# A change to a kernel

A Trainium2 kernel in raw Bass. Each change is traced through the code before it is run; then its result is given, and at the end why.

## The inputs

The reference program's inputs, by name, type and shape:

~~~text
L0_attn_x: float32 [2, 1024, 128]
L0_attn_norm_w: float32 [128]
L0_attn_Wq: float32 [128, 128]
L0_attn_Wk: float32 [128, 128]
L0_attn_Wv: float32 [128, 128]
L0_attn_Wbeta: float32 [8, 128]
L0_attn_bbeta: float32 [8]
L0_attn_Wig: float32 [8, 128]
L0_attn_big: float32 [8]
L0_attn_Wog: float32 [8, 128]
L0_attn_bog: float32 [8]
L0_attn_Wout: float32 [128, 128]
L0_attn_bout: float32 [128]
L0_ffn_wqkv: float32 [2, 128, 1536]
L0_ffn_q_scale: float32 [2, 64]
L0_ffn_k_scale: float32 [2, 64]
L0_ffn_wo: float32 [2, 512, 128]
L0_ffn_ln_g: float32 [2, 128]
L0_ffn_ln_b: float32 [2, 128]
L0_ffn_w1: float32 [2, 128, 682]
L0_ffn_b1: float32 [2, 682]
L0_ffn_w2: float32 [2, 341, 128]
L0_ffn_b2: float32 [2, 128]
L1_attn_wq: float32 [128, 128]
L1_attn_bq: float32 [128]
L1_attn_wk: float32 [128, 128]
L1_attn_bk: float32 [128]
L1_attn_wv: float32 [128, 128]
L1_attn_bv: float32 [128]
L1_attn_wo: float32 [128, 128]
L1_attn_bo: float32 [128]
L1_ffn_w1_w: float32 [512, 128]
L1_ffn_w1_s: float32 [512]
L1_ffn_w2_w: float32 [512, 128]
L1_ffn_w2_s: float32 [512]
L1_ffn_h1_w: float32 [512, 512]
L1_ffn_h1_s: float32 [512]
L1_ffn_h2_w: float32 [512, 512]
L1_ffn_h2_s: float32 [512]
L1_ffn_w3_w: float32 [128, 512]
L1_ffn_w3_s: float32 [128]
L2_attn_gamma: float32 [128]
L2_attn_beta: float32 [128]
L2_attn_W_qkv: float32 [384, 128]
L2_attn_W_out: float32 [128, 128]
L2_ffn_w_gate: float32 [352, 128]
L2_ffn_w_up: float32 [352, 128]
L2_ffn_w_down: float32 [128, 352]
L3_attn_Wq: float32 [128, 128]
L3_attn_Wk: float32 [128, 128]
L3_attn_Wv: float32 [128, 128]
L3_attn_Wo: float32 [128, 128]
L3_attn_Wb: float32 [16, 128]
L3_attn_Wfd: float32 [16, 128]
L3_attn_bfd: float32 [16]
L3_attn_Wsd: float32 [16, 128]
L3_attn_bsd: float32 [16]
L3_attn_Wg: float32 [128, 128]
L3_ffn_w1_w: float32 [512, 128]
L3_ffn_w1_s: float32 [512]
L3_ffn_w2_w: float32 [512, 128]
L3_ffn_w2_s: float32 [512]
L3_ffn_h1_w: float32 [512, 512]
L3_ffn_h1_s: float32 [512]
L3_ffn_h2_w: float32 [512, 512]
L3_ffn_h2_s: float32 [512]
L3_ffn_w3_w: float32 [128, 512]
L3_ffn_w3_s: float32 [128]
~~~

## The kernel

This version passes the check below. Parts that the changes do not touch are left out, as marked.

~~~python
from contextlib import ExitStack
import concourse.bass as bass
from concourse import mybir
ALU = mybir.AluOpType
ACT = mybir.ActivationFunctionType
AX = mybir.AxisListType
F32 = mybir.dt.float32
BF16 = mybir.dt.bfloat16
P = 128
BATCH, SEQ = 2, 1024
TOKENS = BATCH * SEQ
TILES = TOKENS // P
SEQ_TILES = SEQ // P
# ... lines 14 to 17 left out
LA_HEADS, LA_DIM, LA_WIN = 8, 64, 64
LA_INNER = LA_HEADS * LA_DIM
GLU_HID = 341
GLU_PARTS = [(m * P, min(P, GLU_HID - m * P)) for m in range(-(-GLU_HID // P))]
# ... lines 22 to 24 left out
FA_HEADS, FA_DIM = 16, 8
WA_WIN = 32
# ... lines 27 to 57 left out
MASKS = [("ident", P), ("local", TILES * P), ("causal", P), ("band_q", SEQ_TILES * BAND), ("band_k", BAND)]
# ... lines 59 to 61 left out
LAYOUTS = {"L0_ffn": L0_FFN, "L0_attn": L0_ATTN, "L1_ffn": TERNARY, "L1_attn": L1_ATTN, "L2_ffn": L2_FFN,
           "L2_attn": L2_ATTN, "L3_ffn": TERNARY, "L3_attn": L3_ATTN}
def columns(layout):
    at, out = 0, {}
# ... lines 66 to 71 left out
        self.handle, self.done = handle, 0
    def at(self, n):
        return self.handle, self.done + n
class Steps:
    def __init__(self, engine, tally, per_turn=0, turn=None):
        self.engine, self.tally, self.per_turn, self.made = engine, tally, per_turn, 0
# ... lines 78 to 85 left out
class Core:
    def __init__(self, nc, ctx):
# ... lines 88 to 92 left out
        self.ident = sb("ident", [P, P])
        self.masks = sb("masks", [P, sum(n for _, n in MASKS)], BF16)
# ... lines 95 to 100 left out
        self.psum = ctx.enter_context(nc.psum_tensor("psum", [P, 8, BANK], F32))
        self.mask_at = columns(MASKS)
# ... lines 103 to 109 left out
    def mask(self, name):
        at, n = self.mask_at[name]
        return self.masks[:, at:at + n]
# ... lines 113 to 124 left out
        for step, at in order:
# ... lines 126 to 135 left out
def normalise_block(core, source, out, eps, evacuate=None, rms=False, only_transpose=False):
    nc, psum = core.nc, core.psum
    HALF = TILES // 2
# ... lines 139 to 141 left out
    with nc.Block() as block:
        if not only_transpose:
            @block.vector
            def _(dve):
                link = Steps(dve, chain)
                for h in range(2):
                    tiles = range(h * HALF, (h + 1) * HALF)
                    half = slice(h * HALF, (h + 1) * HALF)
                    for i in tiles:
                        last = nc.vector.bn_stats(core.stats[:, i, :], source[:, i, :])
# ... lines 152 to 163 left out
                for h in range(2):
                    need(dve, done_pow, h + 1)
                    for i in range(h * HALF, (h + 1) * HALF):
                        if rms:
                            nc.vector.tensor_scalar(out[:, i, :], source[:, i, :], core.rstd[:, i:i + 1], None,
                                                    ALU.mult).then_inc(normed.handle, 1)
                        else:
                            nc.vector.tensor_scalar(out[:, i, :], source[:, i, :], core.moments[:, i, 0:1],
                                                    core.rstd[:, i:i + 1], ALU.subtract, ALU.mult).then_inc(normed.handle, 1)
            @block.gpsimd
            def _(pool):
                for h in range(2):
                    half = slice(h * HALF, (h + 1) * HALF)
# ... lines 177 to 184 left out
        def _(pe):
            if evacuate is None:
                return
            for g in range(CHUNKS):
                if g >= 2:
                    need(pe, taken, g - 1)
                for j in range(PER_CHUNK):
                    if not only_transpose:
                        need(pe, normed, PER_CHUNK * g + j + 1)
                    last = nc.tensor.transpose(psum[:, g % 2, j * P:(j + 1) * P], out[:, PER_CHUNK * g + j, :], core.ident[:])
# ... lines 195 to 212 left out
class ChunkNorm:
    NAMES = ("half_stats", "moments", "spread_ready", "rstd_ready", "tile_normalised", "bank_transposed", "bank_evacuated")
    def __init__(self, core, source, out, eps, names=NAMES, begun=0, behind=0):
        self.core, self.source, self.out, self.eps = core, source, out, eps
        self.begun, self.behind = begun, behind
# ... lines 218 to 221 left out
    def span(self, c):
        return slice(c * PER_CHUNK, (c + 1) * PER_CHUNK)
    def dve_stats(self, dve, c):
        if c < self.begun:
            return
        core, nc = self.core, self.core.nc
        for i in self.tiles(c):
            last = nc.vector.bn_stats(core.stats[:, i, :], self.source[:, i, :])
        last.then_inc(self.counted.handle, 1)
        dve.wait_ge(*self.counted.at(self.behind + c + 1))
# ... lines 232 to 234 left out
        dve.wait_ge(*self.merged.at(self.behind + c + 1))
        nc.vector.tensor_scalar(core.spread[:, self.span(c)], core.moments[:, self.span(c), 1], self.eps, None,
                                ALU.add).then_inc(self.spread_ready.handle, 1)
    def pool_root(self, pool, c):
        if c < self.begun:
            return
        core, nc = self.core, self.core.nc
        pool.wait_ge(*self.spread_ready.at(self.behind + c + 1))
        nc.gpsimd.tensor_tensor(core.rstd[:, self.span(c)], core.spread[:, self.span(c)], core.minus_half[:, self.span(c)],
                                ALU.pow).then_inc(self.rstd_ready.handle, 1)
    def dve_normalise(self, dve, c):
        if c < self.begun:
            return
        core, nc = self.core, self.core.nc
        dve.wait_ge(*self.rstd_ready.at(self.behind + c + 1))
        for i in self.tiles(c):
            last = nc.vector.tensor_scalar(self.out[:, i, :], self.source[:, i, :], core.moments[:, i, 0:1], core.rstd[:, i:i + 1],
                                           ALU.subtract, ALU.mult)
        last.then_inc(self.normed.handle, 1)
    def pe_turn(self, pe, c, bank):
        if c < self.begun:
            return
        core, nc = self.core, self.core.nc
        pe.wait_ge(*self.normed.at(self.behind + c + 1))
        if c >= 2:
            pe.wait_ge(*self.taken.at(self.behind + c - 1))
        for j, i in enumerate(self.tiles(c)):
            last = nc.tensor.transpose(bank[:, j * P:(j + 1) * P], self.out[:, i, :], core.ident[:])
        last.then_inc(self.turned.handle, 1)
    def act_take(self, act, c, bank):
        if c < self.begun:
            return
        core, nc = self.core, self.core.nc
        act.wait_ge(*self.turned.at(self.behind + c + 1))
# ... lines 269 to 272 left out
def tokens_product(core, weights, take, offset=0):
    nc, psum, zt = core.nc, core.psum, core.zt
    made, taken, chain = core.sem("tokens_product"), core.sem("tokens_product_taken"), core.sem("vector_chain")
    width = weights.shape[1]
    per = BANK // width if BANK % width == 0 else 2
# ... lines 278 to 300 left out
def add_to_x(core, bias=None, also=None):
    nc, x = core.nc, core.x
    def take(g, got, link):
        tiles = slice(g * PER_CHUNK, (g + 1) * PER_CHUNK)
        if bias is not None:
            link(nc.vector.tensor_tensor(x[:, tiles, :], x[:, tiles, :], bias.unsqueeze(1).to_broadcast([P, PER_CHUNK, P]), ALU.add))
# ... lines 307 to 311 left out
    nc, psum, zt = core.nc, core.psum, core.zt
# ... lines 313 to 359 left out
def ternary_ffn(core, area, four_bit=False, ending=False, ahead=False):
    nc, psum, x, zt = core.nc, core.psum, core.x, core.zt
# ... lines 362 to 364 left out
    M = TF_PARTS
    HIDS = M * CHUNKS
    norm = ChunkNorm(core, x, core.y, 1e-5)
    following = ChunkNorm(core, x, core.y, 1e-5, behind=CHUNKS)
    early = NEXT_CHUNKS if ahead else 0
    with ExitStack() as ctx:
# ... lines 371 to 385 left out
        def pe_hidden(pe, step, c):
            name, source = (("h1", ha), ("h2", hb))[step]
# ... lines 388 to 391 left out
            for m in range(M):
# ... lines 393 to 395 left out
                for k in range(M):
                    last = nc.tensor.matmul(psum[:, 4 + n % 2, :], w(name)[:, k * TF_HID + m * P:k * TF_HID + (m + 1) * P],
                                            source[:, c, k, :], start=(k == 0), stop=(k == M - 1))
# ... lines 399 to 427 left out
        def dve_add(dve, c):
# ... lines 429 to 432 left out
            nc.vector.tensor_tensor(scaled[:], down_bank(c).rearrange("p (j n) -> p j n", j=PER_CHUNK),
                                    w("s3").unsqueeze(1).to_broadcast([P, PER_CHUNK, P]), ALU.mult).then_inc(scaled_up.handle, 1)
# ... lines 435 to 517 left out
    ternary_ffn(core, area, ahead=True)
def last_ternary_ffn(core, area):
    ternary_ffn(core, area, ending=True)
def ternary_ffn_and_four_bit_weights(core, area):
    ternary_ffn(core, area, four_bit=True)
def first_l0_ffn(core, area):
    l0_ffn(core, area, opening=True)
def l0_ffn(core, area, opening=False):
    nc, psum, x, y, zt = core.nc, core.psum, core.x, core.y, core.zt
    w = core.weights(area, L0_FFN)
    H, D, W = LA_HEADS, LA_DIM, LA_WIN
# ... lines 529 to 532 left out
        core.sem(n) for n in (
            "qk_product", "v_product", "squared", "square_sums", "safe_square_sums", "norm_logs", "norm_guesses", "refined", "norms",
            "rotary_products", "rotary_sums", "rotated", "qk_turned", "last_keys_moved", "qk_evacuated", "scores", "tops", "shifted_scores", "probs",
            "probs_turned", "probs_evacuated", "v_evacuated", "values", "sums_inverted", "values_normed", "values_turned", "values_evacuated",
            "out_product", "added", "tables", "cleared"))
# ... lines 538 to 542 left out
    M, HALF = len(GLU_PARTS), P // 2
    UPS = M * CHUNKS
    first_cleared, qkv_weights, tables_there, stream_there, masks_there, weights_there = (core.sem(n) for n in (
# ... lines 546 to 549 left out
    with ExitStack() as ctx:
        sb = lambda name, shape, dt=F32: ctx.enter_context(nc.sbuf_tensor(core.fresh(name), shape, dt))
        direct = sb("direct", [P, 2, SEQ_TILES, D])
        cross = sb("cross", [P, 2, SEQ_TILES, D])
# ... lines 554 to 560 left out
        k_t = sb("k_t", [P, K, 3, W])
# ... lines 562 to 568 left out
        moved = sb("moved_halves", [P, TILES, HALF])
# ... lines 570 to 576 left out
        qk_banks, v_bank, score_banks, prob_banks, out_bank = psum[:, 0:2, :], psum[:, 2, :], psum[:, 3:5, :], psum[:, 5:7, :], psum[:, 7, :]
# ... lines 578 to 585 left out
        def turn_banks(n):
            return score_banks if n == 0 else qk_banks
        def pair(u):
            return (score_banks, prob_banks)[u % 2]
# ... lines 590 to 645 left out
                pe.wait_ge(*next_taken.at(3))
            nc.tensor.matmul(v_bank, zt[:, 64 + n * P:64 + (n + 1) * P], w(f"wqkv{l}")[:, 2 * LA_INNER:], start=True, stop=True).then_inc(v_made.handle, 1)
        def pe_turn_qk(pe, l, n):
            if not inside(n):
                return
            g = l * TILES + n
            pe.wait_ge(*rotated.at(g + 1))
            if n:
                pe.wait_ge(*products.at(l * TILES + min(n + 2, TILES)))
            elif l:
                pe.wait_ge(*gated.at(l * UPS))
            for s in range(2):
                for k in range(K):
                    last = nc.tensor.transpose(turn_banks(n)[:, s, k * P:(k + 1) * P],
                                               qk[:, s * H + 2 * k:s * H + 2 * k + 2, :], core.ident[:])
            last.then_inc(qk_turned.handle, 1)
        def pe_scores(pe, l, n):
            if not inside(n):
                return
            g = l * TILES + n
# ... lines 666 to 675 stand in the diff
                        rows = slice(D * s, D * s + D)
                        last = nc.tensor.matmul(score_banks[a * W:(a + 1) * W, s, h * P:(h + 1) * P], q_t[rows, h, a * W:(a + 1) * W],
                                                k_t[rows, h, 0:3 - (1 - a):1 + a, :], start=False, stop=True, skip_group_check=True)
            last.then_inc(scores.handle, 1)
        def pe_turn_p(pe, l, n):
            if not inside(n):
                return
            g = l * TILES + n
            pe.wait_ge(*probs.at(g + 1))
            if g:
                pe.wait_ge(*o_ready.at(g))
            if l and n == 0:
                pe.wait_ge(*gated.at(l * UPS))
            for h in range(H):
                last = nc.tensor.transpose(heads_of(prob_banks)[:, h, :], prob[:, h, :], core.ident[:])
            last.then_inc(p_turned.handle, 1)
        def pe_values(pe, l, n):
            if not inside(n):
                return
            g = l * TILES + n
            pe.wait_ge(*v_taken.at(g + 1))
            pe.wait_ge(*p_taken.at(g + 1))
            for head in range(H):
                for a in range(2):
                    last = nc.tensor.matmul(value_sums(head)[a * W:(a + 1) * W, :], prob_t[:, slot(head), a * W:(a + 1) * W],
                                            v[:, g % 3, a, head, :], start=True, stop=True, skip_group_check=True)
            last.then_inc(values.handle, 1)
        def pe_turn_o(pe, l, n):
# ... lines 704 to 711 left out
            for k in range(K):
                last = nc.tensor.transpose(out_bank[:, k * P:(k + 1) * P], o[:, 2 * k:2 * k + 2, :], core.ident[:])
# ... lines 714 to 770 left out
        def act_take_v(act, l, n):
# ... lines 772 to 781 left out
            nc.scalar.copy(v[0:W, p, 0, :, 0:D], made[0:W])
            nc.scalar.copy(v[W:P, after, 0, :, 0:D], made[W:P]).then_inc(v_taken.handle, 1)
# ... lines 784 to 800 left out
        def dve_rotary(dve, l, n):
# ... lines 802 to 811 left out
            t = n % SEQ_TILES
            nc.vector.tensor_tensor(turn_a[:].rearrange("p (s h) d -> p s h d", s=2), qk_banks.rearrange("p s (h d) -> p s h d", d=D),
                                    direct[:, :, t:t + 1, :].to_broadcast([P, 2, H, D]), ALU.mult)
            for s in range(2):
                partner = qk_banks[:, s, :].rearrange("p (h a d) -> p h a d", h=H, a=2)[:, :, ::-1, :]
                last = nc.vector.tensor_tensor(turn_b[:, s * H:(s + 1) * H, :].rearrange("p h (a d) -> p h a d", a=2), partner,
                                               cross[:, s, t:t + 1, :].to_broadcast([P, H, D]).rearrange("p h (a d) -> p h a d", a=2),
                                               ALU.mult)
            last.then_inc(products.handle, 1)
        def dve_norm_qk(dve, l, n):
# ... lines 822 to 828 left out
            nc.vector.tensor_tensor(qk[:], turn_a[:], norm[:, g % 2].unsqueeze(2).to_broadcast([P, 2 * H, D]), ALU.mult).then_inc(rotated.handle, 1)
        def dve_shift(dve, l, n):
# ... lines 831 to 834 left out
            nc.vector.tensor_reduce(top[:], heads_of(score_banks), AX.X, ALU.max).then_inc(tops.handle, 1)
# ... lines 836 to 838 left out
            nc.vector.tensor_tensor(shifted_scores[:], heads_of(score_banks), top[:].unsqueeze(2).to_broadcast([P, H, P]),
                                    ALU.subtract).then_inc(shifted_s.handle, 1)
        def dve_norm_values(dve, l, n):
# ... lines 842 to 851 left out
            nc.vector.tensor_tensor(o[:].rearrange("p (b h) d -> p b h d", b=2), got[:, :, :, 0:D],
                                    inverse.unsqueeze(3).to_broadcast([P, 2, H // 2, D]), ALU.mult).then_inc(o_ready.handle, 1)
# ... lines 854 to 859 left out
        def dve_tables(dve, l):
            for s, (name, scale) in enumerate((("q", f"qs{l}"), ("k", f"ks{l}"))):
                learned = w(scale).rearrange("p (a d) -> p a d", a=2)
                nc.vector.tensor_tensor(direct[:, s], w("c" + name).rearrange("p (t d) -> p t d", d=D),
                                        w(scale).unsqueeze(1).to_broadcast([P, SEQ_TILES, D]), ALU.mult).then_inc(tables.handle, 1)
                for a in range(2):
                    half = slice(a * D // 2, (a + 1) * D // 2)
                    nc.vector.tensor_tensor(cross[:, s, :, half], w("s" + name).rearrange("p (t d) -> p t d", d=D)[:, :, half],
                                            learned[:, 1 - a, :].unsqueeze(1).to_broadcast([P, SEQ_TILES, D // 2]),
# ... lines 869 to 871 left out
        def sp_shift(sp, l, c):
# ... lines 873 to 875 left out
            sp.dma_start(moved[1:P, at:end, :], y[0:P - 1, at:end, HALF:P]).then_inc(done, 16)
            sp.dma_start(moved[0:1, at + fresh:end, :], y[P - 1:P, at - 1 + fresh:end - 1, HALF:P]).then_inc(done, 16)
            shifted_chunk(sp, l, c)
        def dve_stats(dve, l, c):
# ... lines 880 to 885 left out
            for j in range(PER_CHUNK):
                nc.vector.bn_stats(stats[:, j, 0, :], y[:, c * PER_CHUNK + j, 0:HALF])
# ... lines 888 to 899 left out
        def dve_normalise(dve, l, c):
# ... lines 901 to 904 left out
            for j in range(PER_CHUNK):
                mean, scale = moments[:, c % 2, j, 0:1], rstd[:, c % 2, j:j + 1]
                nc.vector.tensor_scalar(tokens[:, c % 2, j, 0:HALF], y[:, c * PER_CHUNK + j, 0:HALF], mean, scale, ALU.subtract, ALU.mult)
                last = nc.vector.tensor_scalar(tokens[:, c % 2, j, HALF:P], moved[:, c * PER_CHUNK + j, :], mean, scale,
                                               ALU.subtract, ALU.mult)
            last.then_inc(normed.handle, 1)
        def pe_turn_tokens(pe, l, c):
# ... lines 912 to 919 left out
            for j in range(PER_CHUNK):
                last = nc.tensor.transpose(token_bank(c)[:, j * P:(j + 1) * P], tokens[:, c % 2, j, :], core.ident[:])
# ... lines 922 to 926 left out
        def pe_up(pe, l, c, m):
            u, (at, rows) = c * M + m, GLU_PARTS[m]
# ... lines 929 to 935 left out
            for part in range(2):
                last = nc.tensor.matmul(pair(u)[0:rows, part, :], w(f"w1{l}")[:, part * GLU_HID + at:part * GLU_HID + at + rows],
                                        ht[:, c * CHUNK:(c + 1) * CHUNK], start=True, stop=True)
            last.then_inc(up.handle, 1)
        def act_gelu(act, l, c, m):
            u, rows = c * M + m, GLU_PARTS[m][1]
# ... lines 942 to 944 left out
            nc.scalar.activation(gate[0:rows, u % 2, :], pair(u)[0:rows, 1, :], ACT.Gelu,
                                 bias=w(f"b1g{l}")[0:rows, m:m + 1]).then_inc(gelus.handle, 1)
        def dve_gate(dve, l, c, m):
            u, rows = c * M + m, GLU_PARTS[m][1]
# ... lines 949 to 951 left out
            nc.vector.scalar_tensor_tensor(out=hidden[0:rows, c % 2, m, :], in0=pair(u)[0:rows, 0, :],
                                           scalar=w(f"b1a{l}")[0:rows, m:m + 1], in1=gate[0:rows, u % 2, :],
                                           op0=ALU.add, op1=ALU.mult).then_inc(gated.handle, 1)
        def pe_down(pe, l, c):
# ... lines 956 to 967 left out
            for j in range(PER_CHUNK):
                for m, (at, rows) in enumerate(GLU_PARTS):
                    last = nc.tensor.matmul(down_bank(c)[:, j * P:(j + 1) * P], hidden[0:rows, c % 2, m, j * P:(j + 1) * P],
                                            w2[0:rows, m * P:(m + 1) * P], start=(m == 0), stop=(m == M - 1))
            last.then_inc(low.handle, 1)
        def dve_feed(dve, l, c):
            q, tiles = l * CHUNKS + c, slice(c * PER_CHUNK, (c + 1) * PER_CHUNK)
# ... lines 975 to 977 left out
            nc.vector.tensor_tensor(out_sum[:], down_bank(c).rearrange("p (j n) -> p j n", j=PER_CHUNK),
                                    w(f"b2{l}").unsqueeze(1).to_broadcast([P, PER_CHUNK, P]), ALU.add).then_inc(biased.handle, 1)
            dve.wait_ge(*biased.at(q + 1))
            nc.vector.tensor_tensor(y[:, tiles, :], out_sum[:], y[:, tiles, :], ALU.add).then_inc(fed.handle, 1)
        def dve_residual(dve, c):
            tiles = slice(c * PER_CHUNK, (c + 1) * PER_CHUNK)
# ... lines 984 to 986 left out
        def pe_turn_stream(pe, c):
# ... lines 988 to 994 left out
            for j in range(PER_CHUNK):
                last = nc.tensor.transpose(stream_bank(c)[:, j * P:(j + 1) * P], y[:, c * PER_CHUNK + j, :], core.ident[:])
            last.then_inc(next_turned.handle, 1)
        def act_take_stream(act, c):
# ... lines 999 to 1001 left out
            nc.scalar.copy(zt[0:HALF, at:at + CHUNK], bank[0:HALF, :])
            nc.scalar.copy(zt[HALF:P, at + 1:at + 1 + n], bank[HALF:P, 0:n]).then_inc(next_taken.handle, 1)
        def act_take_first(act, c):
# ... lines 1005 to 1009 left out
            nc.scalar.copy(zt[0:HALF, at:at + CHUNK], bank[0:HALF, :])
            nc.scalar.copy(zt[HALF:P, at + 1:at + 1 + n], bank[HALF:P, 0:n]).then_inc(first.taken.handle, 1)
        def act_table(number):
            nc.scalar.add_instruction(mybir.InstLoadActFuncSet(
                name=nc.get_next_instruction_name(), act_func_set_id=number, engine=mybir.EngineType.Activation, ins=[], outs=[]))
        with nc.Block() as block:
            @block.sync
            def _(sp):
                if opening:
                    held = core.areas[area]
                    sp.dma_start(held[:, L0_FIRST:L0_SECOND], core.blobs["L0_ffn"][:, L0_FIRST:L0_SECOND]).then_inc(tables_there.handle, 16)
                    for c in range(1, CHUNKS):
                        load_stream(core, sp, c, stream_there)
                    sp.dma_start(held[:, L0_SECOND:], core.blobs["L0_ffn"][:, L0_SECOND:]).then_inc(weights_there.handle, 16)
                    sp.dma_start(core.areas[1 - area][:, 0:core.blobs["L0_attn"].shape[1]], core.blobs["L0_attn"]
                                 ).then_inc(core.sem("weights_b_arrived").handle, 16)
                for l in range(2):
                    for c in range(CHUNKS):
                        sp_shift(sp, l, c)
            @block.gpsimd
            def _(pool):
                for b in range(BATCH):
                    nc.gpsimd.memset(zt[HALF:P, 64 + b * SEQ:65 + b * SEQ], 0.0).then_inc(first_cleared.handle, 1)
# ... lines 1033 to 1039 stand in the diff
                nc.gpsimd.memset(moved[0:1, 0:TILES:SEQ_TILES, :], 0.0).then_inc(cleared.handle, 1)
                pool.wait_ge(*cleared.at(3))
                for l in range(2):
                    for n in range(TILES):
                        pool_rotary_sum(pool, l, n)
                        pool_norm(pool, l, n)
                        if l == 0 and n == 0:
                            first.pool_root(pool, 1)
                            first.pool_root(pool, 2)
                        if l == 0 and n == 2:
                            first.pool_root(pool, 3)
                    for c in range(CHUNKS):
                        pool_root(pool, l, c)
            @block.tensor
            def _(pe):
                for l in range(2):
                    if l == 0:
                        first.pe_turn(pe, 0, psum[:, first_bank[0], :])
                        pe.wait_ge(*qkv_weights.at(16))
                        pe.wait_ge(*first.taken.at(1))
                        pe_qk(pe, l, 0)
# ... lines 1061 to 1067 stand in the diff
                            pe.wait_ge(*first.taken.at((n + 2) // PER_CHUNK + 1))
                        pe_qk(pe, l, n + 2)
                        if l == 0 and n == 0:
                            first.pe_turn(pe, 1, psum[:, first_bank[1], :])
                            first.pe_turn(pe, 2, psum[:, first_bank[2], :])
                        if l == 0 and n == 1:
                            pe.wait_ge(*first.taken.at(3))
                        pe_turn_p(pe, l, n - 1)
                        if l == 0 and n == 3:
                            pe.wait_ge(*weights_there.at(0))
                        pe_out(pe, l, n - 3)
                        if n:
                            pe_scores(pe, l, n)
                        pe_values(pe, l, n - 1)
                        if l == 0 and n == 2:
                            pe.wait_ge(*first.taken.at(CHUNKS))
                        pe_turn_o(pe, l, n - 2)
                        pe_turn_qk(pe, l, n + 1)
                        if l == 0 and n == 1:
# ... lines 1087 to 1303 left out
def normalise_twice(core, source, out, eps, eps_after, evacuate, once=None, on_pool=None, on_vector=None, on_sync=None):
    nc, psum = core.nc, core.psum
    HALF = TILES // 2
# ... lines 1307 to 1309 left out
    halves = [slice(h * HALF, (h + 1) * HALF) for h in range(2)]
    with ExitStack() as ctx:
        after, rstd_after = (ctx.enter_context(nc.sbuf_tensor(core.fresh(n), [P, TILES], F32)) for n in ("spread_after", "rstd_after"))
        with nc.Block() as block:
            @block.vector
            def _(dve):
                link = Steps(dve, chain)
                for h in range(2):
                    for i in range(h * HALF, (h + 1) * HALF):
                        last = nc.vector.bn_stats(core.stats[:, i, :], source[:, i, :])
                    link(last)
                    for i in range(h * HALF, (h + 1) * HALF):
# ... lines 1322 to 1327 left out
                for h, half in enumerate(halves):
# ... lines 1329 to 1332 left out
                    if once is not None:
                        for i in range(h * HALF, (h + 1) * HALF):
                            last = nc.vector.tensor_scalar(once[:, i, :], source[:, i, :], core.moments[:, i, 0:1], core.rstd[:, i:i + 1],
                                                           ALU.subtract, ALU.mult)
                        link(last)
                for h, half in enumerate(halves):
                    dve.wait_ge(*pow_after.at(h + 1))
                    link(nc.vector.tensor_tensor(core.rstd[:, half], core.rstd[:, half], rstd_after[:, half], ALU.mult))
                    for i in range(h * HALF, (h + 1) * HALF):
                        nc.vector.tensor_scalar(out[:, i, :], source[:, i, :], core.moments[:, i, 0:1], core.rstd[:, i:i + 1],
# ... lines 1343 to 1361 left out
            def _(pe):
                for g in range(CHUNKS):
                    if g >= 2:
                        pe.wait_ge(*taken.at(g - 1))
                    for j in range(PER_CHUNK):
                        pe.wait_ge(*normed.at(PER_CHUNK * g + j + 1))
                        last = nc.tensor.transpose(psum[:, g % 2, j * P:(j + 1) * P], out[:, PER_CHUNK * g + j, :], core.ident[:])
# ... lines 1369 to 1378 left out
def l0_attn(core, area):
    nc, psum, x, y, zt = core.nc, core.psum, core.x, core.y, core.zt
    H, D, G, L = GA_HEADS, GA_DIM, 2, SEQ_TILES
    R, S = H // G, 2 * GA_DIM
# ... lines 1383 to 1392 left out
    with ExitStack() as ctx:
        sb = lambda name, shape, dt=F32: ctx.enter_context(nc.sbuf_tensor(core.fresh(name), shape, dt))
        later, both, picks = sb("ga_later", [P, P]), sb("ga_both", [P, P]), sb("ga_picks", [P, 3])
        wout = sb("ga_wout", [P, G, P])
        v_s = sb("ga_values", [P, TILES, H, S])
        def on_vector(dve, link):
            nc.vector.tensor_reduce(picks[:, 0:1], core.ident[:, 0:P:S], AX.X, ALU.add)
            link(nc.vector.tensor_reduce(picks[:, 1:2], core.ident[:, 1:P:S], AX.X, ALU.add))
            nc.vector.tensor_scalar(picks[:, 2:3], picks[:, 1:2], -1.0, None, ALU.mult).then_inc(prepared.handle, 1)
        def on_pool(pool):
            nc.gpsimd.memset(wout[:], 0.0).then_inc(cleared.handle, 1)
            for plain_w, swapped in (("wq", "wqs"), ("wk", "wks")):
                nc.gpsimd.tensor_copy(w(plain_w).rearrange("p (h s) -> p h s", s=S)[:, :, D:S],
                                      w(swapped).rearrange("p (h s) -> p h s", s=S)[:, :, 0:D]).then_inc(prepared.handle, 1)
            nc.gpsimd.tensor_scalar(later[:], w("upper"), -1.0, 1.0, ALU.mult, ALU.add).then_inc(prepared.handle, 1)
            half = lambda t, i: t[:].rearrange("p (r s d) -> p r s d", s=2, d=D)[:, :, i, :]
            for i in range(2):
                nc.gpsimd.tensor_tensor(half(both, i), half(core.ident, 0), half(core.ident, 1), ALU.add).then_inc(prepared.handle, 1)
# ... lines 1411 to 1459 left out
        def dve_value_gate(dve, c):
            dve.wait_ge(*vg_made.at(c + 1))
            for b in range(2):
                i = slice(c * PER_CHUNK + 2 * b, c * PER_CHUNK + 2 * b + 2)
                nc.vector.tensor_copy(v_s[:, i, :, 0:D], vg(c)[:, b, :, 0:P].rearrange("p j (h d) -> p j h d", d=D))
            nc.vector.tensor_tensor(gate[:, c * PER_CHUNK:(c + 1) * PER_CHUNK, :].rearrange("p (b j) m -> p b j m", b=2), vg(c)[:, :, :, P:KINDS],
                                    w("bg").unsqueeze(1).unsqueeze(1).to_broadcast([P, 2, 2, 3 * H]), ALU.add).then_inc(vg_taken.handle, 1)
# ... lines 1467 to 1475 left out
        with nc.Block() as block:
# ... lines 1477 to 1498 left out
            def _(dve):
# ... lines 1500 to 1516 left out
                for m in range(7, PRODUCTS):
                    dve_rotate(dve, m)
                    if m % 2 == 0 and m < 16:
                        i = slice((m - 8) * 2, (m - 8) * 2 + 4)
                        nc.vector.tensor_tensor(v_s[:, i, :, 0:D], v_s[:, i, :, 0:D],
                                                gate[:, i, H:2 * H].unsqueeze(3).to_broadcast([P, 4, H, D]), ALU.mult).then_inc(gates_done.handle, 1)
# ... lines 1523 to 1527 left out
        rows = sb("ga_rows", [P, 2, 2, H, S])
# ... lines 1529 to 1544 left out
        tile = lambda n: slice(n * P, (n + 1) * P)
        def pool_rows(pool, n):
            if n >= 2:
                pool.wait_ge(*forms.at(n - 1))
            nc.gpsimd.tensor_copy(rows[:, n % 2], gate[:, n, :].rearrange("p (k h) -> p k h", k=3)[:, 0:3:2, :].unsqueeze(3).to_broadcast([P, 2, H, S])
                                  ).then_inc(rows_made.handle, 1)
        def pe_forms(pe, n):
# ... lines 1552 to 1556 left out
            flat = rows[:, n % 2].rearrange("p k h s -> p (k h s)")
            for g in range(G):
                nc.tensor.matmul(f_at[:, g * P:(g + 1) * P], flat[:, g * P:(g + 1) * P], w("upper"), start=True, stop=True)
            for g in range(G):
                nc.tensor.matmul(gate_at[:, g * P:(g + 1) * P], flat[:, GP + g * P:GP + (g + 1) * P], core.ident[:], start=True, stop=True)
            nc.tensor.matmul(factor_at, later[:], gate[:, n, 0:H], start=True, stop=True)
            for g in range(G):
                last = nc.tensor.transpose(turned_at[:, g * P:(g + 1) * P], k_t[:, g, tile(n)], core.ident[:])
            last.then_inc(forms.handle, 1)
        def pe_scores(pe, n):
# ... lines 1567 to 1569 left out
            for r in range(R):
                nc.tensor.matmul(e_banks[:, r, :], core.mask("ident"), core.mask("causal").unsqueeze(1).to_broadcast([P, G, P]),
                                 start=True, stop=False, skip_group_check=True)
            for g in range(G):
                for r in range(R):
                    at = slice(S * r, S * (r + 1))
                    nc.tensor.matmul(e_banks[:, r, g * P:(g + 1) * P], left[at, n % 2, g, :], right[at, n % 2, g, :],
                                     start=False, stop=True, skip_group_check=True, tile_position=(S * r, 0))
            for g in range(G):
                for r in range(R):
                    at = slice(S * r, S * (r + 1))
                    last = nc.tensor.matmul(s_banks[:, r, g * P:(g + 1) * P], k_t[at, g, tile(n)], q_t[at, g, tile(n)],
                                            start=True, stop=True, skip_group_check=True, tile_position=(S * r, 0))
# ... lines 1583 to 1592 left out
        def pe_values(pe, n):
# ... lines 1594 to 1598 left out
            if passes(n):
                pe.wait_ge(*v_scaled.at(past(n) + 1))
                for g in range(G):
                    for r in range(R):
                        at = slice(S * r, S * (r + 1))
                        nc.tensor.matmul(update_at[at, g * S:(g + 1) * S], k_tok[:, n % 2, g, at], v_f[:, n % 2, g * R + r, :],
                                         start=True, stop=True, skip_group_check=True, tile_position=(0, S * r))
# ... lines 1606 to 1608 left out
            for g in range(G):
                if n % L:
                    for r in range(R):
                        at = slice(S * r, S * (r + 1))
                        nc.tensor.matmul(values_at[at, g * P:(g + 1) * P], state[at, n % 2, g, :], q_g[at, n % 2, g, :],
                                         start=True, stop=False, skip_group_check=True, tile_position=(S * r, S * r))
                for r in range(R):
                    at = slice(S * r, S * (r + 1))
                    last = nc.tensor.matmul(values_at[at, g * P:(g + 1) * P], v_s[:, n, g * R + r, :], weights[:, r, g * P:(g + 1) * P],
                                            start=(n % L == 0), stop=True, skip_group_check=True, tile_position=(0, S * r))
# ... lines 1619 to 1635 left out
        def act_decays(act, n):
            act.wait_ge(*exponents.at(n + 1))
            for half in range(2):
                at = slice(2 * half, 2 * half + 2)
                nc.scalar.activation(decay[:, at, :], e_banks[:, at, :], ACT.Exp).then_inc(decays.handle, 1)
        def dve_scale(dve, n):
# ... lines 1642 to 1645 left out
            if passes(n):
                dve.wait_ge(*key_factors.at(n + 1))
                nc.vector.tensor_tensor(v_f[:, p], v_s[:, n], factor[:, p, :].unsqueeze(2).to_broadcast([P, H, S]), ALU.mult).then_inc(v_scaled.handle, 1)
        def dve_weights(dve, n):
            for half in range(2):
                at = slice(2 * half, 2 * half + 2)
# ... lines 1652 to 1681 left out
        with nc.Block() as block:
            @block.gpsimd
            def _(pool):
                pool_rows(pool, 0)
                pool_rows(pool, 1)
                for c in range(CHUNKS):
                    tiles = x[:, c * PER_CHUNK:(c + 1) * PER_CHUNK, :]
                    nc.gpsimd.tensor_tensor(tiles, tiles, w("bout").unsqueeze(1).to_broadcast([P, PER_CHUNK, P]), ALU.add).then_inc(biased.handle, 1)
# ... lines 1690 to 1721 left out
class Stacks:
    PARTS = [(a, b) for a in range(3) for b in range(3)]
    def __init__(self, core, ctx, before, behind, room=None):
        nc = core.nc
        sb = lambda name, shape, dt: ctx.enter_context(nc.sbuf_tensor(core.fresh(name), shape, dt))
        self.before, self.behind = before, behind
# ... lines 1728 to 1732 left out
    def place(self, core, engine, which, b, ready=None):
        placed = core.sem(("q_parts_placed", "k_parts_placed")[which])
        to, at = (self.q, 0) if which == 0 else (self.k, self.before)
# ... lines 1736 to 1741 left out
    def fill_first(self, core, q, k):
# ... lines 1743 to 1745 left out
        with nc.Block() as block:
# ... lines 1747 to 1760 left out
            def _(pool):
                nc.gpsimd.memset(self.k[64:STACK, :, :], 1.0).then_inc(cleared.handle, 1)
                if self.before:
                    need(pool, cleared, 1)
                    nc.gpsimd.memset(self.k[0:96, :, 0:self.before], 0.0).then_inc(cleared.handle, 1)
# ... lines 1766 to 1799 left out
def value_tokens(core, out, weights, bias):
# ... lines 1801 to 1807 left out
    def take(g, got, link):
        to = out[:, g * PER_CHUNK:(g + 1) * PER_CHUNK, :, 0:FA_DIM]
# ... lines 1810 to 1816 left out
def l1_attn(core, area):
    nc, psum, x, y, zt = core.nc, core.psum, core.x, core.y, core.zt
    w = core.weights(area, L1_ATTN)
    H, D, T = FA_HEADS, FA_DIM, SEQ_TILES
    OUT_AFTER = (FA_HEADS // 2 + 2, FA_HEADS // 2 + 3)
    GROUP, PAIRS = 32, BATCH * (FA_HEADS // 2)
# ... lines 1823 to 1835 left out
        core.sem(n) for n in (
            "max_scores", "max_read", "rows_split", "rows_stored", "rows_placed", "scores", "probs", "values_staged", "probs_used",
            "sums_taken", "sums_turned", "normed"))
# ... lines 1839 to 1844 left out
    with ExitStack() as ctx:
# ... lines 1846 to 1854 left out
        sums = sb("fa_sums", [P, 2, CHUNK])
        top = sb("fa_top", [P, 2, 2, T])
        top_turned = sb("fa_top_turned", [P, GROUP])
        rows = sb("fa_rows", [P, 2, GROUP], BF16)
# ... lines 1859 to 1878 left out
        def place(sp, g, sides=(0, 1)):
# ... lines 1880 to 1884 left out
            for which in sides:
                to = (stack_q, stack_k)[which]
# ... lines 1887 to 1893 left out
        def place_second(pool, g, which):
            b, q = g // PER_SEQ, g % PER_SEQ
            to, tokens = second_stack(g)[which], slice(which * CHUNK, SEQ)
# ... lines 1897 to 1908 left out
        def sp_rows(sp, g):
# ... lines 1910 to 1912 left out
            sp.dma_start(max_dram.rearrange("b c i r -> (b c) i r"), rows[:]).then_inc(rows_stored.handle, 16)
# ... lines 1914 to 1978 left out
        def dve_max(dve, s, link):
# ... lines 1980 to 1984 left out
            if t == T - 1:
# ... lines 1986 to 1990 left out
                nc.vector.tensor_tensor(rows[:, 1, :], top_turned[:], rows[:, 0, :], ALU.subtract).then_inc(rows_ready.handle, 1)
# ... lines 1992 to 2031 left out
        with nc.Block() as block:
# ... lines 2033 to 2070 left out
            def _(pe):
# ... lines 2072 to 2081 left out
                def value_product(c):
# ... lines 2083 to 2085 left out
                    for j in range(PER_CHUNK):
                        at = (c * PER_CHUNK + j) * P
                        nc.tensor.matmul(psum[:, 6 + c % 2, j * P:(j + 1) * P], zt[:, at:at + P], w("wv"), start=(j == 0), stop=False,
                                         skip_group_check=True)
                    nc.tensor.matmul(psum[:, 6 + c % 2, :], one_row[0:1, :], w("bv")[0:1, :].unsqueeze(1).to_broadcast([1, PER_CHUNK, P]),
                                     start=False, stop=True, skip_group_check=True).then_inc(v_made.handle, 1)
# ... lines 2092 to 2138 left out
            def _(act):
                def parts(u):
                    act.wait_ge(*rotated.at(u + 1))
                    nc.scalar.copy(part_chunk(u, 0), chunk(u)).then_inc(high.handle, 1)
                    act.wait_ge(*rest.at(u + 1))
# ... lines 2144 to 2175 left out
            def _(dve):
# ... lines 2177 to 2187 left out
                def take_high(u):
                    dve.wait_ge(*high.at(u + 1))
                    nc.vector.tensor_tensor(chunk(u), chunk(u), part_chunk(u, 0), ALU.subtract).then_inc(rest.handle, 1)
# ... lines 2191 to 2247 left out
    link(nc.vector.tensor_reduce(biggest, source, AX.X, ALU.max, apply_absolute_value=True))
# ... lines 2249 to 2257 left out
class FourBitWeights:
    def __init__(self, core, area, ctx):
        self.core, self.area = core, area
# ... lines 2261 to 2281 left out
        core, nc, psum = self.core, self.core.nc, self.core.psum
# ... lines 2283 to 2287 left out
        for m, (at, rows) in enumerate(Q4_PARTS):
# ... lines 2289 to 2292 left out
        self.core.nc.scalar.activation(self.step, self.step, ACT.Copy, scale=Q4_MAGIC).then_inc(self.steps.handle, 1)
    def on_scalar_take(self, act):
        nc, psum, area = self.core.nc, self.core.psum, self.core.areas[self.area]
# ... lines 2296 to 2299 left out
        for m, (at, rows) in enumerate(Q4_PARTS):
            nc.scalar.copy(down[0:rows, m * P:(m + 1) * P], psum[0:rows, 2, m * P:(m + 1) * P]).then_inc(self.taken.handle, 1)
# ... lines 2302 to 2304 left out
def l2_ffn(core, area):
    nc, psum, x, y, zt = core.nc, core.psum, core.x, core.y, core.zt
# ... lines 2307 to 2318 left out
    with ExitStack() as ctx:
# ... lines 2320 to 2367 left out
        def dve_x_round(dve, link, c):
            dve.wait_ge(*x_steps.at(c + 1))
            q4_round(nc, link, x_of(c), x_step[:, c % 2, :])
            nc.vector.tensor_tensor(blocks(x_of(c)), blocks(x_step[:, c % 2, :]),
                                    x_small[c % 2][1].unsqueeze(2).to_broadcast([P, XB, Q4_BLOCK]), ALU.mult).then_inc(x_ready.handle, 1)
# ... lines 2373 to 2400 left out
        def dve_hidden_round(dve, link, c, fill):
            h, own, scale = hidden[:, c % 3, :], step[:, c % 2, :], small[c % 2][1]
            dve.wait_ge(*steps.at(c + 1))
            half = PER_CHUNK // 2
            for j in ((slice(0, half), slice(half, PER_CHUNK)) if c == CHUNKS - 1 else (slice(0, PER_CHUNK),)):
# ... lines 2406 to 2417 left out
                nc.vector.tensor_tensor(hidden_q[:, c % 2, j, 0:Q4_HID].rearrange("p j (b e) -> p j b e", e=Q4_BLOCK),
                                        own[:, at].rearrange("p (j b e) -> p j b e", j=count, e=Q4_BLOCK),
                                        scale[:, j.start * NB:j.stop * NB].rearrange("p (j b) -> p j b", j=count).unsqueeze(3)
                                        .to_broadcast([P, count, NB, Q4_BLOCK]), ALU.mult).then_inc(ready.handle, 1)
# ... lines 2422 to 2588 left out
def l2_attn(core, area):
    nc, psum, x, y, zt = core.nc, core.psum, core.x, core.y, core.zt
    w = core.weights(area, L2_ATTN)
    H, D, T, W = FA_HEADS, FA_DIM, SEQ_TILES, WA_WIN
    BLOCKS, KEYS, ROWS, QUADS, PAIRS = P // WA_WIN, 2 * WA_WIN, 32, FA_HEADS // 4, FA_HEADS // 2
# ... lines 2594 to 2608 left out
    with ExitStack() as ctx:
# ... lines 2610 to 2615 left out
        mask = sb("wa_mask", [P, 2, KEYS], BF16)
# ... lines 2617 to 2622 left out
        after, root_after, both = (sb(n, [P, TILES]) for n in ("wa_spread_after", "wa_rstd_after", "wa_rstd_both"))
        wq_rows = sb("wa_wq_rows", [P, P, BLOCKS])
        wk_rows = sb("wa_wk_rows", [P, BLOCKS, P, BLOCKS])
        own = sb("wa_own_block", [P, BLOCKS])
        o_t = sb("wa_out_turned", [P, 2, CHUNK])
        score_banks, turn_banks, out_bank, v_bank = (
# ... lines 2629 to 2700 left out
        def dve_query_rows(dve, g):
            dve.wait_ge(*own_set.at(1))
            dve.wait_ge(*query_rows_made.at(g + 1))
            nc.vector.tensor_tensor(q_rows[:, g, 0:PER_CHUNK], psum[:, g, :].rearrange("p (t c w) -> p t c w", c=BLOCKS, w=W),
                                    own[:].unsqueeze(1).unsqueeze(3).to_broadcast([P, PER_CHUNK, BLOCKS, W]), ALU.mult).then_inc(query_rows_taken.handle, 1)
# ... lines 2706 to 2729 left out
        def spread_queries(engine, n, block, placed):
            of = slice(n * PER_CHUNK, (n + 1) * PER_CHUNK)
            for g in range(QUADS):
                engine.dma_start(q_rows[block:P:BLOCKS, g, of, block, :],
                                 dense[0][ROWS * g:ROWS * (g + 1), n * CHUNK:(n + 1) * CHUNK].rearrange(
                                     "p (t c w) -> p t c w", c=BLOCKS, w=W)[:, :, block, :]).then_inc(placed[n - 1].handle, 16)
# ... lines 2736 to 2764 left out
        def pe_scores(pe, n):
# ... lines 2766 to 2773 left out
                nc.tensor.matmul(score_banks[:, j, :], core.mask("ident"), mask[:, min(n % T, 1):min(n % T, 1) + 1, :].to_broadcast([P, QUADS, KEYS]),
                                 start=True, stop=False, skip_group_check=True)
            for g in range(QUADS):
                for j in range(4):
                    rows = slice(ROWS * j, ROWS * (j + 1))
# ... lines 2779 to 2781 left out
        def pe_v(pe, n):
            if n:
                pe.wait_ge(*v_taken.at(n))
            for c in range(BLOCKS):
                at = 64 + n * P + (c - 1) * W
                for r in range(2):
                    last = nc.tensor.matmul(v_bank[r * KEYS:(r + 1) * KEYS, c * KEYS:(c + 1) * KEYS], zt[:, at:at + KEYS],
                                            w("wv").rearrange("p (h r j d) -> p j h r d", h=2, r=2, j=4)[:, :, :, r, :], start=True, stop=True,
                                            skip_group_check=True, tile_position=(0, r * KEYS))
# ... lines 2791 to 2842 left out
        def dve_norm(dve, n):
# ... lines 2844 to 2847 left out
            nc.vector.tensor_tensor(o[:, n, :].rearrange("p (g j d) -> p j g d", j=4, d=D), got[:, :, :, 0:D],
                                    rec[:].rearrange("p (j g) -> p j g", j=4).unsqueeze(3).to_broadcast([P, 4, QUADS, D]), ALU.mult).then_inc(normed.handle, 1)
        with nc.Block() as block:
            @block.gpsimd
            def _(pool):
# ... lines 2853 to 2872 left out
                for c in range(BLOCKS):
                    rows = slice(c * W, (c + 1) * W)
                    nc.gpsimd.tensor_copy(mask[rows], band[rows, 0:2, c * W:c * W + KEYS]).then_inc(masks_set.handle, 1)
# ... lines 2876 to 2935 left out
            def _(act):
                nc.scalar.add_instruction(mybir.InstLoadActFuncSet(
                    name=nc.get_next_instruction_name(), act_func_set_id=EXP_AND_LN, engine=mybir.EngineType.Activation, ins=[], outs=[]))
                nc.scalar.copy(wq_rows[:], w("wq").unsqueeze(2).to_broadcast([P, P, BLOCKS])).then_inc(wq_made.handle, 1)
# ... lines 2940 to 2963 left out
            def _(dve):
# ... lines 2965 to 2974 left out
                nc.vector.tensor_reduce(own[:], core.ident[:].rearrange("p (n c) -> p c n", c=BLOCKS), AX.X, ALU.add).then_inc(own_set.handle, 1)
# ... lines 2976 to 3006 left out
def l3_attn(core, area):
    nc, psum, x, y, zt = core.nc, core.psum, core.x, core.y, core.zt
    w = core.weights(area, L3_ATTN)
    L, S, K = RA_STEP, RA_SEG, 3
# ... lines 3011 to 3014 left out
        core.sem(n) for n in (
            "product", "activated", "keys_taken", "gated", "biased_queries", "tables", "faded", "states", "steps", "sums_turned", "sums_taken",
            "vector_chain", "starts_set", "read", "read_second", "read_added", "read_whole", "outputs", "out_product", "added"))
# ... lines 3018 to 3038 left out
        runs = early + [(name, c) for name in ("wb", "wfd", "wsd", "wg", "wq") for c in range(CHUNKS)]
# ... lines 3040 to 3234 left out
def fetch(core, area, source):
    ready = core.sem(f"weights_{'ab'[area]}_arrived")
    with core.nc.Block() as block:
        @block.sync
        def _(sp):
            sp.dma_start(core.areas[area][:, 0:source.shape[1]], source).then_inc(ready.handle, 16)
# ... lines 3241 to 3252 left out
    b, at = c * CHUNK // SEQ, c * CHUNK % SEQ
    sp.dma_start(core.x[:, c * PER_CHUNK:(c + 1) * PER_CHUNK, :],
                 core.x_in[b, at:at + CHUNK, :].rearrange("(i p) d -> p i d", p=P)).then_inc(there.handle, 16)
def macaron_d4(nc, x_in, blobs, out, stages=STAGES):
    with ExitStack() as ctx:
        core = Core(nc, ctx)
        core.x_in, core.blobs, core.out = x_in, blobs, out
        loaded = core.sem("inputs_arrived")
        half = core.sem("constants_set")
        with nc.Block() as block:
            @block.sync
            def _(sp):
                sp.dma_start(core.ident[:], blobs["constants"]).then_inc(loaded.handle, 16)
                load_stream(core, sp, 0, loaded)
                sp.dma_start(core.areas[0][:, 0:L0_FIRST], blobs["L0_ffn"][:, 0:L0_FIRST]).then_inc(core.sem("qkv_weights_arrived").handle, 16)
# ... lines 3268 to 3306 left out
def _tables():
# ... lines 3308 to 3337 left out
    local = np.where((k >= q) & (k <= q + 64), f(0), off).astype(f)
    first = np.where(k < 64, off, local).astype(f)
    masks = np.zeros((128, 16, 128), f)
# ... lines 3341 to 3357 left out
def _blobs(a):
# ... lines 3359 to 3398 left out
    W = a["L2_attn_W_qkv"]
# ... lines 3400 to 3406 left out
    blobs = {name: _pack(LAYOUTS[name], parts[name]) for name in LAYOUTS}
# ... lines 3408 to 3424 left out
~~~

## The check

Each version is built for the chip and then run in the instruction-level simulator with its race detector on. The run must end, and the outputs must be finite and agree with the reference within bounds. A version can fail by a data race, a semaphore race, a deadlock, NaN or inf, wrong values, a read of memory that it has not written, or a refusal by the build. The simulator fills memory that was never written with NaN and refuses most reads of bytes that still belong to an earlier tile. The race detector takes semaphore waits and drains, with what follows from them, as order. Queue order serves between TensorE's matmuls and transposes, except in the row-tile case below; on another engine it does not order a compute instruction's write after an earlier compute instruction's read, whatever the distance. It also counts as data races, when nothing orders them, two engines on one PSUM bank and 32-partition quadrant, reads included; two matmuls from different row tiles of one tiling mode into one bank and quadrant; and two Pool instructions in which different Q7 cores both read or both write the same 16 partitions, the cores being counted from each operand's start partition. A wait on an engine's compute instruction covers its earlier compute instructions. Most reads of SBUF or PSUM bytes last written under another tensor's name are refused, padding included.

## Change 1, to the kernel above

~~~diff
--- before.py
+++ after.py
@@ -666,10 +666,13 @@
             if g:
                 pe.wait_ge(*shifted_s.at(g))
             pe.wait_ge(*qk_taken.at(g + 1))
+            kind = min(n % SEQ_TILES, 1)
             for s in range(2):
-                nc.tensor.matmul(score_banks[:, s, :], core.mask("ident"),
-                                 core.mask("local")[:, n * P:(n + 1) * P].unsqueeze(1).to_broadcast([P, H // 2, P]),
-                                 start=True, stop=False, skip_group_check=True)
+                for a in range(2):
+                    rows, block = slice(HALF * ((a + s) % 2), HALF * ((a + s) % 2) + HALF), 2 * s + kind
+                    nc.tensor.matmul(score_banks[a * W:(a + 1) * W, s, :], core.mask("ident")[rows, rows],
+                                     core.mask("local")[rows, block * P:(block + 1) * P].unsqueeze(1).to_broadcast([HALF, H // 2, P]),
+                                     start=True, stop=False, skip_group_check=True)
             for h in range(K):
                 for a in range(2):
                     for s in range(2):
@@ -1033,7 +1036,12 @@
                 pool.wait_ge(*first_cleared.at(BATCH))
                 first.pool_root(pool, 0)
                 if opening:
-                    pool.dma_start(core.masks[:], core.blobs["masks"]).then_inc(masks_there.handle, 16)
+                    here, before, behind = core.mask_at["local"][0], slice(0, HALF), slice(HALF, P)
+                    own, swapped, rest = slice(0, here + 2 * P), slice(here + 2 * P, here + 4 * P), slice(here + 4 * P, None)
+                    for to, rows, source in ((own, slice(0, P), core.blobs["masks"][:, own]), (rest, slice(0, P), core.blobs["masks"][:, rest]),
+                                             (swapped, before, core.blobs["masks"][behind, here:here + 2 * P]),
+                                             (swapped, behind, core.blobs["masks"][before, here:here + 2 * P])):
+                        pool.dma_start(core.masks[rows, to], source).then_inc(masks_there.handle, 16)
                 pool.wait_ge(*first.normed.at(1))
                 nc.gpsimd.memset(k_t[:, :, 1:3, :], 0.0).then_inc(cleared.handle, 1)
                 nc.gpsimd.memset(v[:], 1.0).then_inc(cleared.handle, 1)
@@ -1061,7 +1069,7 @@
                         pe_qk(pe, l, 1)
                         pe_turn_qk(pe, l, 0)
                         pe_v(pe, l, 0)
-                        pe.wait_ge(*masks_there.at(16))
+                        pe.wait_ge(*masks_there.at(64))
                         pe_scores(pe, l, 0)
                     for n in range(TILES - 1):
                         if l == 0 and (n + 2) % PER_CHUNK == 0 and n + 2 < TILES:
~~~

### Trace

1. The hunks, in order.
   - Hunk 1 is in `pe_scores`. Two full-array mask matmuls (K=128, M=128) become four with K=64 and M=64. They write `score_banks` (PSUM banks 3 and 4) and read `core.mask("ident")` and `core.mask("local")`. The local block index changes from `n` to `2 * s + kind`.
   - Hunk 2 is on the Pool queue. One DMA into `core.masks` becomes four, each adding 16 to `masks_there`. Blocks 2 and 3 of "local" receive blocks 0 and 1 with partition halves exchanged.
   - Hunk 3 is on the PE queue. `masks_there.at(16)` becomes `masks_there.at(64)`.

2. Shapes and constants. `HALF = P // 2` = 64, `D = LA_DIM` = 64, `W = LA_WIN` = 64, `H // 2` = 4. `score_banks = psum[:, 3:5, :]`, so s=0 is bank 3 and s=1 is bank 4. The stationary operand `core.mask("ident")[rows, rows]` is [64, 64] and the moving one is [64, 4, 128], or 512 columns. The output is 64 partitions by one bank, at most 512 fp32. Both SBUF operands start at the same partition, 0 or 64, and the output starts at 0 or 64. All of these are legal starts, and both inputs come from the BF16 `masks` tensor.

3. Do the DMAs cover every column once? `own` is columns 0 to here+256, `swapped` is here+256 to here+512 in two partition halves, and `rest` is here+512 to the end. "local" spans 2048 columns, so both block pairs lie inside it. The destinations are disjoint. Source and destination widths match at 256 columns for the swapped pieces, each with 64 partitions. No byte of `masks` is left unwritten.

4. Does the wait cover all four? Four DMAs at 16 each make 64, and the PE waits for 64 before the first `pe_scores(pe, l, 0)`. The Trainium skill's DMA page warns that an intermediate value on a shared semaphore does not identify the DMA that landed. Here the value awaited is the full total of all four, so every piece has landed. The PE line closes the question for this reader. Other readers of `masks_there`, if any, are in omitted lines.

5. Do the values survive? The four trips for n=0 (kind 0):
   - s=0, a=0: rows 0:64, block 0, output partitions 0:64 of bank 3. That is original rows 0:64 of block 0.
   - s=0, a=1: rows 64:128, block 0, output 64:128 of bank 3. That is original rows 64:128.
   - s=1, a=0: rows 64:128, block 2, output 0:64 of bank 4. Rows 64:128 of block 2 were loaded from `core.blobs["masks"][before, ...]`, original rows 0:64.
   - s=1, a=1: rows 0:64, block 2, output 64:128 of bank 4. These came from `behind`, original rows 64:128.

   All four halves carry the right data. For n=5, kind is 1 and blocks 1 and 3 are used. For n=8, 8 % 8 = 0 gives kind 0, the second sequence's first tile. For n=15, kind is 1. The printed `first` and `local` suggest only these two kinds of block, but the lines that fill `masks` are left out. No contradiction is visible.

6. Are the accumulation bits right? Each `start=True` matmul clears bank × written quadrants: a=0 clears quadrants 0 and 1, a=1 clears 2 and 3. It then sets all 512 columns. The a=1 start does not disturb the a=0 half. Each later score matmul with `start=False` writes 64 partitions inside one of these pairs and finds its bits set. Numerically, with completed writes in issue order, the sum is right.

7. Which row tiles write one bank and quadrant? The mask matmuls now have a row position given by `HALF * ((a + s) % 2)`. The score matmuls that follow use `rows = slice(D * s, D * s + D)`, a row position of 64·s. Both kinds are 64 rows by 64 columns, hence one tiling mode.
   - Bank 3, a=0: mask tile (0, 0), score tile (0, 0). Same row tile.
   - Bank 3, a=1: mask tile (64, 64), score tile (0, 64). The row tile differs; both write partitions 64:128, quadrants 2 and 3.
   - Bank 4, a=0: mask tile (64, 0), score tile (64, 0). Same row tile.
   - Bank 4, a=1: mask tile (0, 64), score tile (64, 64). Differs again, on quadrants 2 and 3.

   Previously the mask matmul used all 128 rows, so it was not a row tile of the scores' mode.

8. Does anything order the differing pair? The issue order is mask s0a0, s0a1, s1a0, s1a1, then for h=0 scores a0s0, a0s1, a1s0, a1s1. Mask s0a1 and score h=0, a=1, s=0 are four instructions later on the same queue. The waits on `shifted_s` and `qk_taken` stand before all of them, and the only increment, `last.then_inc(scores.handle, 1)`, stands after all. Neither a wait nor a drain stands between. The Trainium skill's PSUM page says two TensorE writes from different row tiles into one bank × quadrant at once raise a collision or give wrong sums, and the check does not take queue order across row tiles. The pair is unordered at the first tile, n=0, l=0, and again at every tile.

9. Could the two a-halves of one bank clash among themselves? Mask s0a0 is tile (0, 0) on quadrants 0 and 1, mask s0a1 is tile (64, 64) on quadrants 2 and 3. The quadrants are disjoint, so that pair is clean. The fault is confined to a=1, mask against score.

10. Remaining places. The earlier reader of banks 3 and 4, `dve_shift`, is held off by `shifted_s.at(g)` for g ≥ 1. At l=0, n=0, `pe_turn_qk` uses `score_banks` through `turn_banks(0)`, and `qk_taken.at(g + 1)` stands before the mask matmuls. The Pool DMAs follow `first.pool_root(pool, 0)` and write a tensor that no other printed instruction touches then. These hold.

11. Weighing. The loads, count, values and flags close. The fault met first, on every schedule, is the a=1 mask matmul against the a=1 score matmul in banks 3 and 4, quadrants 2 and 3: different row tiles of the 64-row mode with no wait between. The forecast is a PSUM data race reported at the first `pe_scores`. A remaining doubt lies only in the unseen mask construction, and it would come later.

Verdict before the run: it fails with a data race (chance of passing: 5 in 100).

### Result

The version failed with a data race.

~~~text
PsumBankConflict: PSUM bank conflict (core 0): PE WRITE(psum) and the earlier PE WRITE(psum) both use PSUM bank 3, partitions 64-95, and nothing orders them: the earlier instruction is PE instruction #19 and engine PE is only synchronized with PE instructions through #16. PSUM collision: two Tensor Engine matmuls from different row tiles (stationary operands at SBUF partitions 64 and 0, tiling mode 64x64) write the same PSUM bank quadrant (partitions 64-127 and 64-127) without ordering. The PE array runs different row tiles of one tiling mode concurrently; on trn2 this is NRT error 1004 (PSUM_COLLISION) at 4 or more fp32 columns per matmul and silently wrong sums at 1-2 columns.
Prior Instruction I-688 :  PE Matmult out=[dt.float32@psum_set+263680:[[4096, 64], [1, 512]]] in=[dt.bfloat16@masks_set+239744:[[3744, 64], [0, 4], [1, 128]], dt.bfloat16@masks_set+239680:[[3744, 64], [1, 64]]] start_tensor_calc=True stop_tensor_calc=False tile_size=(64, 64) tile_position=(64, 64) 
Current Instruction I-693 :  PE Matmult out=[dt.float32@psum_set+263680:[[4096, 64], [1, 128]]] in=[dt.float32@k_t_13_set:[[768, 64], [128, 2], [1, 64]], dt.float32@q_t_12_set+64:[[512, 64], [1, 64]]] start_tensor_calc=False stop_tensor_calc=True tile_size=(64, 64) tile_position=(0, 64) 
~~~

## Trying a fix

Step 7 found it, step 8 the missing order. I-688 is the mask matmul s=0, a=1 at `tile_position=(64, 64)`; I-693, PE #19, is the score matmul at (0, 64). Both write bank 3. Mask rows must follow `s`, with the block chosen by `(a + s) % 2`.

~~~diff
--- before.py
+++ after.py
@@ -670,5 +670,5 @@
             for s in range(2):
                 for a in range(2):
-                    rows, block = slice(HALF * ((a + s) % 2), HALF * ((a + s) % 2) + HALF), 2 * s + kind
+                    rows, block = slice(HALF * s, HALF * s + HALF), 2 * ((a + s) % 2) + kind
                     nc.tensor.matmul(score_banks[a * W:(a + 1) * W, s, :], core.mask("ident")[rows, rows],
                                      core.mask("local")[rows, block * P:(block + 1) * P].unsqueeze(1).to_broadcast([HALF, H // 2, P]),
~~~

Bank 3 now gets masks and scores only from row tile 0, bank 4 only from 64. Where a equals s, the straight block already holds the wanted half; otherwise the exchanged block does, so the values stay right and the loads still serve. The start flags and the wait for 64 are unchanged. What remains open is the unprinted mask construction and other users of `masks_there`; both seem small risks. Chance of passing: 91 in 100.

The patched version passed the check.

The run confirms that the race is gone with values within bounds; the patched version was not run on a chip. The patch cures the fault without added order. All four 64-row tiles are still used, and all four loads are kept; only the pairing of rows and blocks changes. The try's "I-693, PE #19" is false: the message gives #19 to the earlier instruction, the mask matmul I-688. No other printed place needs the same repair.

## Why change 1 failed

The deciding rule is on the Trainium skill's PSUM page and in the message: queue order does not separate TensorE writes from different row tiles of one tiling mode in one bank and quadrant. Before the change the mask matmul took all 128 rows, so it was no row tile of the scores' mode. The hazard is real on trn2: that page measured error 1004 at 4 or more fp32 columns; whether this pair overlaps in time was not run.

The trace in hindsight. The forecast was right. Step 7 decided it by tabulating row tiles, and step 8 found no order between the writes.

Step 8 is false in one count: "are four instructions later on the same queue". In the issue order it lists, mask s0a1 is second and score a1s0 is seventh, so it is five later with four between.

Step 5 rested on left-out lines for the mask contents. The patched version uses the same four loads and the same two kinds of block, and its pass settles that doubt, and step 4's about other readers of `masks_there`, in the simulator. Step 10 took the increment of `qk_taken` from left-out lines; that of `shifted_s` is printed in `dve_shift`.

To carry over. When a matmul is split into row tiles, tabulate the tiling mode and the stationary start partition of each piece against every other matmul into the same bank and quadrant. Two matmuls of one tiling mode must share a row tile there or be ordered by a wait or a drain.
